# A change to a kernel

A Trainium2 kernel in Tile for eight cores. Each change is traced through the code before it is run; then its result is given, and at the end why.

## The inputs

From the reference program:

~~~python
kernel_name = 'mk_xattn_seq_d1_seqx_r2_9a43aa'
~~~

The reference program's inputs, by name, type and shape, before any split over the cores:

~~~text
x: bfloat16 [8, 512, 1024]
ctx_2048: bfloat16 [8, 512, 1024]
mask_Bx1xSxS2_ff0: bfloat16 [8, 1, 512, 512]
L0_xattn_Wq: bfloat16 [1024, 1024]
L0_xattn_bq: bfloat16 [1024]
L0_xattn_Wk: bfloat16 [1024, 256]
L0_xattn_bk: bfloat16 [256]
L0_xattn_Wv: bfloat16 [1024, 256]
L0_xattn_bv: bfloat16 [256]
L0_xattn_Wo: bfloat16 [1024, 1024]
L0_xattn_bo: bfloat16 [1024]
L0_xattn_gamma: bfloat16 [1024]
L0_xattn_beta: bfloat16 [1024]
~~~

## The kernel

This version passes the check below.

~~~python
import concourse.bass as bass
import concourse.tile as tile
from concourse import mybir
from concourse.libnrt import (
    PhysicalAddress,
    get_dma_mask_from_physical,
    logical_to_physical_core_id,
)
from concourse.masks import make_identity
from contextlib import ExitStack
F32 = mybir.dt.float32
BF16 = mybir.dt.bfloat16
ACT = mybir.ActivationFunctionType
ALU = mybir.AluOpType
AX = mybir.AxisListType
ENG = mybir.EngineType
CORES = ("core_a", "core_b", "hbm")
def input_shard_spec():
    return {
        "x": (CORES, None, None),
        "ctx_2048": (CORES, None, None),
        "mask_Bx1xSxS2_ff0": (CORES, None, None, None),
    }
def kernel(tc, ins, outs):
    nc = tc.nc
    out = outs[0]
    x = ins["x"]
    ctx = ins["ctx_2048"]
    mask = ins["mask_Bx1xSxS2_ff0"]
    Wq, bq = ins["L0_xattn_Wq"], ins["L0_xattn_bq"]
    Wk, bk = ins["L0_xattn_Wk"], ins["L0_xattn_bk"]
    Wv, bv = ins["L0_xattn_Wv"], ins["L0_xattn_bv"]
    Wo, bo = ins["L0_xattn_Wo"], ins["L0_xattn_bo"]
    gamma, beta = ins["L0_xattn_gamma"], ins["L0_xattn_beta"]
    SCALE = 1.0 / (32.0 ** 0.5)
    EPS = 1e-6
    es = ExitStack()
    with es:
        P1 = es.enter_context(tc.sbuf_pool(name="persist", bufs=1))
        WK = es.enter_context(tc.sbuf_pool(name="work", bufs=2))
        PT = es.enter_context(tc.sbuf_pool(name="ptp", bufs=10))
        PS_S = es.enter_context(tc.psum_pool(name="ps_s", bufs=5))
        PS_M = es.enter_context(tc.psum_pool(name="ps_m", bufs=3))
        xT = P1.tile([128, 8, 512], BF16, name="xT")
        cT = P1.tile([128, 8, 512], BF16, name="cT")
        wq = P1.tile([128, 8, 1024], BF16, name="wq")
        wk = P1.tile([128, 8, 256], BF16, name="wk")
        wv = P1.tile([128, 8, 256], BF16, name="wv")
        wo = P1.tile([128, 8, 1024], BF16, name="wo")
        qT = P1.tile([128, 8, 512], BF16, name="qT")
        kT = P1.tile([128, 2, 512], BF16, name="kT")
        v1 = P1.tile([128, 4, 8, 33], BF16, name="v1")
        em = P1.tile([128, 4, 512], BF16, name="em")
        xr = P1.tile([128, 4, 1024], BF16, name="xr")
        brow = P1.tile([10, 128], BF16, name="brow")
        bqk = P1.tile([128, 10], F32, name="bqk")
        bqt, bkt = bqk[:, 0:8], bqk[:, 8:10]
        bvb = P1.tile([128, 256], BF16, name="bvb")
        bob = P1.tile([128, 1024], BF16, name="bob")
        gab = P1.tile([128, 1024], BF16, name="gab")
        beb = P1.tile([128, 1024], BF16, name="beb")
        ident = P1.tile([128, 128], BF16, name="ident")
        recip = P1.tile([128, 4, 32], F32, name="recip")
        nhalf = P1.tile([128, 1], F32, name="nhalf")
        rmax = P1.tile([128, 4], F32, name="rmax")
        nmax = P1.tile([128, 4], F32, name="nmax")
        arena = P1.tile([128, 28, 1024], BF16, name="arena")
        wqr = arena[:, 0:8, :]
        mk = arena[:, 8:10, :].rearrange("p a n -> p (a n)").rearrange("p (c s) -> p c s", c=4)
        emn = arena[:, 10:12, :].rearrange("p a n -> p (a n)").rearrange("p (c s) -> p c s", c=4)
        make_identity(nc, ident[:])
        nc.vector.memset(nhalf[:], -0.5)
        nc.vector.memset(v1[:, :, :, 32:33], 1.0)
        def wview(W, c0, c1, b0=0, b1=8):
            return W[b0 * 128:b1 * 128, c0:c1].rearrange("(b p) n -> p b n", p=128)
        for a in range(2):
            nc.gpsimd.dma_start(
                out=brow[a * 4:a * 4 + 4, :].rearrange("j (g d) -> j g d", g=4),
                in_=bq[a * 512:(a + 1) * 512].rearrange("(g j d) -> j g d", g=4, j=4))
        nc.gpsimd.dma_start(out=brow[8:10, :], in_=bk.rearrange("(a r) -> a r", a=2))
        nc.sync.dma_start_transpose(out=cT[:, :, 0:256], in_=ctx[0, 0:256])
        nc.scalar.dma_start(out=wk[:, :, 0:128], in_=wview(Wk, 0, 128))
        nc.scalar.dma_start(out=wqr[:, 0:4, 0:512], in_=wview(Wq, 0, 512, 0, 4))
        nc.scalar.dma_start(out=wqr[:, 4:8, 0:512], in_=wview(Wq, 0, 512, 4, 8))
        nc.sync.dma_start_transpose(out=xT[:, :, 0:256], in_=x[0, 0:256])
        nc.scalar.dma_start(out=mk, in_=mask[0, 0].rearrange("(c p) s -> p c s", p=128))
        nc.sync.dma_start_transpose(out=cT[:, :, 256:512], in_=ctx[0, 256:512])
        nc.scalar.dma_start(out=wv[:], in_=wview(Wv, 0, 256))
        nc.scalar.dma_start(out=bvb[:], in_=bv[:].partition_broadcast(128))
        nc.scalar.dma_start(out=wk[:, :, 128:256], in_=wview(Wk, 128, 256))
        nc.sync.dma_start(out=wqr[:, :, 512:1024], in_=wview(Wq, 512, 1024))
        nc.sync.dma_start_transpose(out=xT[:, :, 256:512], in_=x[0, 256:512])
        nc.sync.dma_start(out=xr[:], in_=x[0].rearrange("(c p) n -> p c n", p=128))
        nc.sync.dma_start(out=bob[:], in_=bo[:].partition_broadcast(128))
        nc.sync.dma_start(out=wo[:], in_=wview(Wo, 0, 1024))
        nc.sync.dma_start(out=gab[:], in_=gamma[:].partition_broadcast(128))
        nc.sync.dma_start(out=beb[:], in_=beta[:].partition_broadcast(128))
        def misc(dt=F32, n=512):
            return PS_M.tile([128, n], dt, name="misc", tag="misc")
        def bias_prep():
            pb = misc(BF16, 1024)
            nc.tensor.transpose(pb[:, 0:10], brow[:], ident[0:10, 0:10])
            nc.vector.tensor_copy(out=bqk[:], in_=pb[:, 0:10])
        def mask_exp():
            nc.vector.tensor_reduce(out=rmax[:], in_=mk, op=ALU.max, axis=AX.X)
            nc.vector.tensor_scalar(out=nmax[:], in0=rmax[:], scalar1=-1.0, scalar2=None, op0=ALU.mult)
            for lc in range(4):
                nc.scalar.activation(emn[:, lc, :], mk[:, lc, :], ACT.Exp, bias=nmax[:, lc:lc + 1], scale=1.0)
        def mask_t(hf):
            pt = misc(BF16, 1024)
            for c2 in range(2):
                for lc in range(4):
                    c = hf * 2 + c2
                    nc.tensor.transpose(pt[:, (c2 * 4 + lc) * 128:(c2 * 4 + lc + 1) * 128],
                                        emn[:, lc, c * 128:(c + 1) * 128], ident[:])
            nc.vector.tensor_copy(out=em[:, hf * 2:hf * 2 + 2, :].rearrange("p c l -> p (c l)"), in_=pt[:])
        def perm_q(a, b2, eng):
            B = slice(b2 * 4, b2 * 4 + 4)
            src = wqr[:, B, a * 512:(a + 1) * 512].rearrange("p b (g j d) -> p b g j d", g=4, j=4)
            dst = wq[:, B, a * 512:(a + 1) * 512].rearrange("p b (j g d) -> p b g j d", g=4, j=4)
            for j in range(4):
                eng.tensor_copy(out=dst[:, :, :, j, :], in_=src[:, :, :, j, :])
        def evict_bias(dst, src, b, eng):
            if eng == "act":
                nc.scalar.activation(dst, src, ACT.Identity, bias=b, scale=1.0)
            else:
                nc.vector.tensor_scalar(out=dst, in0=src, scalar1=b, scalar2=None, op0=ALU.add)
        def proj_k(a, h, eng="dve"):
            H = slice(h * 256, h * 256 + 256)
            ps = misc()
            for b in range(8):
                nc.tensor.matmul(ps[:, 0:256], wk[:, b, a * 128:(a + 1) * 128], cT[:, b, H], start=b == 0, stop=b == 7)
            evict_bias(kT[:, a, H], ps[:, 0:256], bkt[:, a:a + 1], eng)
        def proj_q(a, j, h, eng="dve"):
            H = slice(h * 256, h * 256 + 256)
            ps = misc()
            for b in range(8):
                nc.tensor.matmul(ps[:, 0:256], wq[:, b, a * 512 + j * 128:a * 512 + (j + 1) * 128], xT[:, b, H],
                                 start=b == 0, stop=b == 7)
            evict_bias(qT[:, a * 4 + j, H], ps[:, 0:256], bqt[:, a * 4 + j:a * 4 + j + 1], eng)
        def proj_v(c):
            ps = misc()
            for b in range(8):
                nc.tensor.matmul(ps[:, 0:256], cT[:, b, c * 128:(c + 1) * 128], wv[:, b, :], start=b == 0, stop=b == 7)
            nc.vector.tensor_tensor(out=v1[:, c, :, 0:32], in0=ps[:, 0:256].rearrange("p (g d) -> p g d", d=32),
                                    in1=bvb[:].rearrange("p (g d) -> p g d", d=32), op=ALU.add)
        pts = {}
        def burst(lc, a, c):
            L = slice(lc * 128, (lc + 1) * 128)
            pt = PT.tile([128, 4, 512], BF16, name="pt", tag="pt")
            pts[lc, a, c] = pt
            sps = []
            for g in range(4):
                sp = PS_S.tile([128, 512], F32, name="sp", tag="sp")
                r = slice(32 * g, 32 * g + 32)
                nc.tensor.matmul(sp[:], kT[r, a, c * 128:(c + 1) * 128],
                                 qT[r, a * 4:a * 4 + 4, L], start=True, stop=True)
                sps.append(sp)
            for g in range(4):
                nc.scalar.activation(pt[:, g, :], sps[g][:], ACT.Exp, scale=SCALE)
            v = pt[:].rearrange("p g (j l) -> p (g j) l", j=4)
            e = em[:, c, L].unsqueeze(1).to_broadcast([128, 16, 128])
            eng = nc.gpsimd if c == 0 else nc.vector
            eng.tensor_tensor(out=v, in0=v, in1=e, op=ALU.mult)
        os_ = {}
        def pv(lc, a, gp):
            if a == 0 and gp == 0:
                os_[lc] = WK.tile([128, 1024], BF16, name="o", tag="o")
            o = os_[lc]
            ps = misc()
            for hh in range(8):
                g, j = gp * 2 + hh // 4, hh % 4
                for c in range(4):
                    nc.tensor.matmul(ps[:, hh * 33:hh * 33 + 33],
                                     pts[lc, a, c][:, g, j * 128:(j + 1) * 128], v1[:, c, a * 4 + g, :],
                                     start=c == 0, stop=c == 3)
            h0 = a * 16 + gp * 8
            pvv = ps[:, 0:264].rearrange("p (h e) -> p h e", e=33)
            nc.vector.reciprocal(recip[:, lc, h0:h0 + 8], pvv[:, :, 32])
            nc.vector.tensor_tensor(out=o[:, h0 * 32:(h0 + 8) * 32].rearrange("p (h d) -> p h d", d=32),
                                    in0=pvv[:, :, 0:32],
                                    in1=recip[:, lc, h0:h0 + 8].unsqueeze(2).to_broadcast([128, 8, 32]),
                                    op=ALU.mult)
        oTs, ys, sts = {}, {}, {}
        def otr(lc, a):
            if a == 0:
                oTs[lc] = WK.tile([128, 8, 128], BF16, name="oT", tag="oT")
            tp = misc(BF16, 1024)
            for b in range(4):
                nc.tensor.transpose(tp[:, b * 128:(b + 1) * 128],
                                    os_[lc][:, a * 512 + b * 128:a * 512 + (b + 1) * 128], ident[:])
            nc.vector.tensor_copy(out=oTs[lc][:, a * 4:a * 4 + 4, :].rearrange("p b l -> p (b l)"), in_=tp[:, 0:512])
        ops = {}
        def oproj(lc, n, b0, b1):
            N = slice(n * 512, (n + 1) * 512)
            if b0 == 0:
                ops[lc, n] = misc()
            ps = ops[lc, n]
            for b in range(b0, b1):
                nc.tensor.matmul(ps[:], oTs[lc][:, b, :], wo[:, b, N], start=b == 0, stop=b == 7)
            if b1 < 8:
                return
            if n == 0:
                ys[lc] = WK.tile([128, 1024], BF16, name="y", tag="y")
                sts[lc] = WK.tile([128, 2, 6], F32, name="st", tag="st")
            y, st = ys[lc], sts[lc]
            nc.vector.tensor_tensor(out=y[:, N], in0=ps[:], in1=xr[:, lc, N], op=ALU.add)
            nc.vector.bn_stats(out=st[:, n, :], in_=y[:, N])
            if n == 1:
                finish(lc)
        rank0 = {}
        def finish(lc):
            y, st = ys[lc], sts[lc]
            mv = WK.tile([128, 2], F32, name="mv", tag="mv")
            nc.vector.bn_aggr(out=mv[:], in_=st[:].rearrange("p a b -> p (a b)"))
            ve = WK.tile([128, 1], F32, name="ve", tag="ve")
            nc.vector.tensor_scalar(out=ve[:], in0=mv[:, 1:2], scalar1=EPS, scalar2=None, op0=ALU.add)
            rs = WK.tile([128, 1], F32, name="rs", tag="rs")
            nc.gpsimd.tensor_tensor(out=rs[:], in0=ve[:], in1=nhalf[:], op=ALU.pow)
            yo = WK.tile([128, 1024], BF16, name="yo", tag="yo")
            nc.vector.tensor_scalar(out=yo[:], in0=y[:], scalar1=mv[:, 0:1], scalar2=rs[:],
                                    op0=ALU.subtract, op1=ALU.mult)
            nc.vector.tensor_tensor(out=yo[:], in0=yo[:], in1=gab[:], op=ALU.mult)
            nc.vector.tensor_tensor(out=yo[:], in0=yo[:], in1=beb[:], op=ALU.add)
            send(lc, yo)
        coll = {}
        def send(lc, yo):
            cc = coll["cc"]
            sem = cc.sems[lc]
            R = slice(lc * 128, (lc + 1) * 128)
            for arm in tc.SwitchCoreId([ENG.Pool, ENG.SP], n=256):
                rank = arm.logical % 8
                root = logical_to_physical_core_id(arm.logical - rank, arm.node_id_4, trn_type="TRN2")
                if rank != 0:
                    pa = PhysicalAddress.from_phys(root, node_id=arm.node_id_4)
                    slot = (rank - 1) * 4 + lc
                    cc.remote_dma(
                        arena[:, slot, :], yo[:], remote_sem=sem, pid=pa.pnc, routing_id=pa.rid,
                        dma_engine_mask=get_dma_mask_from_physical(arm.pa.phys, root))
                else:
                    inc = 0
                    for r in range(1, 8):
                        src = logical_to_physical_core_id(arm.logical + r, arm.node_id_4, trn_type="TRN2")
                        inc += bin(get_dma_mask_from_physical(src, root)).count("1")
                    av = arena[:].rearrange("p (r c) n -> p r c n", c=4)[:, :, lc, :]
                    if lc == 0:
                        cc.wait_entry_barrier(synchronizes=[arena[:]])
                    nc.sync.dma_start(out=out[0, R, :], in_=yo[:])
                    cc.wait_inc(sem, inc, acquire=[av])
                    nc.sync.dma_start(out=out[1:8, R, :].rearrange("r p f -> p r f"), in_=av)
        units = [(0, 0), (1, 0), (0, 1), (1, 1), (2, 0), (2, 1), (3, 0), (3, 1)]
        bursts = [(lc, a, c) for lc, a in units for c in range(4)]
        work = []
        def add(cost, after, f, *args):
            work.append((cost, after, f, args))
        for c in range(4):
            add(1.1, 0, proj_v, c)
        add(1.1, 0, proj_k, 1, 0)
        add(1.1, 0, proj_k, 1, 1)
        for j in range(4):
            add(1.1, 0, proj_q, 1, j, 0)
        for gp in range(2):
            add(0.85, 5, pv, 0, 0, gp)
        for gp in range(2):
            add(0.85, 9, pv, 1, 0, gp)
        for j in range(4):
            add(1.1, 0, proj_q, 0, j, 1)
        for gp in range(2):
            add(0.85, 13, pv, 0, 1, gp)
        add(0.3, 14, otr, 0, 0)
        for j in range(2):
            add(1.1, 0, proj_q, 1, j, 1)
        add(0.3, 14, otr, 0, 1)
        for n in range(2):
            add(2.1, 15, oproj, 0, n, 0, 8)
        for j in range(2, 4):
            add(1.1, 0, proj_q, 1, j, 1)
        for gp in range(2):
            add(0.85, 17, pv, 1, 1, gp)
        add(0.3, 18, otr, 1, 0)
        for gp in range(2):
            add(0.85, 21, pv, 2, 0, gp)
        add(0.3, 18, otr, 1, 1)
        for n in range(2):
            add(2.1, 19, oproj, 1, n, 0, 8)
        for gp in range(2):
            add(0.85, 25, pv, 2, 1, gp)
        add(0.3, 25, otr, 2, 0)
        add(0.3, 26, otr, 2, 1)
        for n in range(2):
            add(2.1, 26, oproj, 2, n, 0, 8)
        for gp in range(2):
            add(0.85, 29, pv, 3, 0, gp)
        add(0.3, 30, otr, 3, 0)
        for n in range(2):
            add(1.05, 30, oproj, 3, n, 0, 4)
        for gp in range(2):
            add(0.85, 32, pv, 3, 1, gp)
        add(0.3, 32, otr, 3, 1)
        for n in range(2):
            add(1.05, 32, oproj, 3, n, 4, 8)
        with tc.manual_schedule(engines={ENG.PE}):
            for b2 in range(2):
                perm_q(0, b2, nc.vector)
            bias_prep()
            proj_k(0, 0)
            mask_exp()
            for j in range(4):
                proj_q(0, j, 0, "act" if j % 2 else "dve")
            proj_k(0, 1)
            mask_t(0)
            mask_t(1)
            burst(*bursts[0])
            for b2 in range(2):
                perm_q(1, b2, nc.vector)
            for lc in range(4):
                nc.gpsimd.tensor_tensor(out=xr[:, lc, :], in0=xr[:, lc, :], in1=bob[:], op=ALU.add)
            coll["cc"] = es.enter_context(
                tc.collective(replica_groups=[list(range(8))], shared_outs=[arena[:]], sems=4))
            total = sum(w[0] for w in work)
            done, wi = 0.0, 0
            for k in range(1, 33):
                target = total * k / 32.0
                while wi < len(work) and (k == 32 or (done < target and work[wi][1] <= k - 1)):
                    cost, after, f, args = work[wi]
                    f(*args)
                    done += cost
                    wi += 1
                if k < 32:
                    burst(*bursts[k])
~~~

## The check

Each version is built for the chip and then run in the instruction-level simulator with its race detector on. The run must end, and the outputs must be finite and agree with the reference within bounds. A version can fail by a data race, a semaphore race, a deadlock, NaN or inf, wrong values, a read of memory that it has not written, or a refusal by the build. The simulator fills memory that was never written with NaN and refuses most reads of bytes that still belong to an earlier tile. Tile gives a tile its slot at its first write; tiles of one tag take their slots in the order in which the code first writes them, while other ready work may be reordered; a deadlock over slots is found when the kernel is built.

## Change 1, to the kernel above

~~~diff
--- before.py
+++ after.py
@@ -79,15 +79,15 @@
                 in_=bq[a * 512:(a + 1) * 512].rearrange("(g j d) -> j g d", g=4, j=4))
         nc.gpsimd.dma_start(out=brow[8:10, :], in_=bk.rearrange("(a r) -> a r", a=2))
         nc.sync.dma_start_transpose(out=cT[:, :, 0:256], in_=ctx[0, 0:256])
-        nc.scalar.dma_start(out=wk[:, :, 0:128], in_=wview(Wk, 0, 128))
-        nc.scalar.dma_start(out=wqr[:, 0:4, 0:512], in_=wview(Wq, 0, 512, 0, 4))
-        nc.scalar.dma_start(out=wqr[:, 4:8, 0:512], in_=wview(Wq, 0, 512, 4, 8))
-        nc.sync.dma_start_transpose(out=xT[:, :, 0:256], in_=x[0, 0:256])
-        nc.scalar.dma_start(out=mk, in_=mask[0, 0].rearrange("(c p) s -> p c s", p=128))
+        nc.scalar.dma_start(out=wk[:], in_=wview(Wk, 0, 256))
         nc.sync.dma_start_transpose(out=cT[:, :, 256:512], in_=ctx[0, 256:512])
         nc.scalar.dma_start(out=wv[:], in_=wview(Wv, 0, 256))
         nc.scalar.dma_start(out=bvb[:], in_=bv[:].partition_broadcast(128))
-        nc.scalar.dma_start(out=wk[:, :, 128:256], in_=wview(Wk, 128, 256))
+        nc.scalar.dma_start(out=wqr[:, 0:4, 0:512], in_=wview(Wq, 0, 512, 0, 4))
+        nc.scalar.dma_start(out=wqr[:, 4:8, 0:512], in_=wview(Wq, 0, 512, 4, 8))
+        nc.sync.dma_start_transpose(out=xT[:, :, 0:128], in_=x[0, 0:128])
+        nc.sync.dma_start(out=mk, in_=mask[0, 0].rearrange("(c p) s -> p c s", p=128))
+        nc.sync.dma_start_transpose(out=xT[:, :, 128:256], in_=x[0, 128:256])
         nc.sync.dma_start(out=wqr[:, :, 512:1024], in_=wview(Wq, 512, 1024))
         nc.sync.dma_start_transpose(out=xT[:, :, 256:512], in_=x[0, 256:512])
         nc.sync.dma_start(out=xr[:], in_=x[0].rearrange("(c p) n -> p c n", p=128))
@@ -95,15 +95,19 @@
         nc.sync.dma_start(out=wo[:], in_=wview(Wo, 0, 1024))
         nc.sync.dma_start(out=gab[:], in_=gamma[:].partition_broadcast(128))
         nc.sync.dma_start(out=beb[:], in_=beta[:].partition_broadcast(128))
+        tail = []
         def misc(dt=F32, n=512):
+            if tail:
+                return PS_S.tile([128, n], dt, name="spt", tag="sp")
             return PS_M.tile([128, n], dt, name="misc", tag="misc")
         def bias_prep():
             pb = misc(BF16, 1024)
             nc.tensor.transpose(pb[:, 0:10], brow[:], ident[0:10, 0:10])
             nc.vector.tensor_copy(out=bqk[:], in_=pb[:, 0:10])
-        def mask_exp():
+        def mask_max():
             nc.vector.tensor_reduce(out=rmax[:], in_=mk, op=ALU.max, axis=AX.X)
             nc.vector.tensor_scalar(out=nmax[:], in0=rmax[:], scalar1=-1.0, scalar2=None, op0=ALU.mult)
+        def mask_exp():
             for lc in range(4):
                 nc.scalar.activation(emn[:, lc, :], mk[:, lc, :], ACT.Exp, bias=nmax[:, lc:lc + 1], scale=1.0)
         def mask_t(hf):
@@ -114,12 +118,16 @@
                     nc.tensor.transpose(pt[:, (c2 * 4 + lc) * 128:(c2 * 4 + lc + 1) * 128],
                                         emn[:, lc, c * 128:(c + 1) * 128], ident[:])
             nc.vector.tensor_copy(out=em[:, hf * 2:hf * 2 + 2, :].rearrange("p c l -> p (c l)"), in_=pt[:])
-        def perm_q(a, b2, eng):
+        def perm_q(a, b2, engs):
             B = slice(b2 * 4, b2 * 4 + 4)
             src = wqr[:, B, a * 512:(a + 1) * 512].rearrange("p b (g j d) -> p b g j d", g=4, j=4)
             dst = wq[:, B, a * 512:(a + 1) * 512].rearrange("p b (j g d) -> p b g j d", g=4, j=4)
             for j in range(4):
-                eng.tensor_copy(out=dst[:, :, :, j, :], in_=src[:, :, :, j, :])
+                if engs[j] == "act":
+                    nc.scalar.copy(dst[:, :, :, j, :], src[:, :, :, j, :])
+                else:
+                    eng = nc.vector if engs[j] == "dve" else nc.gpsimd
+                    eng.tensor_copy(out=dst[:, :, :, j, :], in_=src[:, :, :, j, :])
         def evict_bias(dst, src, b, eng):
             if eng == "act":
                 nc.scalar.activation(dst, src, ACT.Identity, bias=b, scale=1.0)
@@ -131,13 +139,22 @@
             for b in range(8):
                 nc.tensor.matmul(ps[:, 0:256], wk[:, b, a * 128:(a + 1) * 128], cT[:, b, H], start=b == 0, stop=b == 7)
             evict_bias(kT[:, a, H], ps[:, 0:256], bkt[:, a:a + 1], eng)
-        def proj_q(a, j, h, eng="dve"):
-            H = slice(h * 256, h * 256 + 256)
-            ps = misc()
-            for b in range(8):
-                nc.tensor.matmul(ps[:, 0:256], wq[:, b, a * 512 + j * 128:a * 512 + (j + 1) * 128], xT[:, b, H],
-                                 start=b == 0, stop=b == 7)
-            evict_bias(qT[:, a * 4 + j, H], ps[:, 0:256], bqt[:, a * 4 + j:a * 4 + j + 1], eng)
+        qps = {}
+        def proj_q(lc, a, j0, j1):
+            L = slice(lc * 128, (lc + 1) * 128)
+            if j0 == 0:
+                qps[lc, a] = misc()
+            ps = qps[lc, a]
+            for j in range(j0, j1):
+                for b in range(8):
+                    nc.tensor.matmul(ps[:, j * 128:(j + 1) * 128],
+                                     wq[:, b, a * 512 + j * 128:a * 512 + (j + 1) * 128], xT[:, b, L],
+                                     start=b == 0, stop=b == 7)
+            if j1 == 4:
+                nc.vector.tensor_tensor(out=qT[:, a * 4:a * 4 + 4, L],
+                                        in0=ps[:].rearrange("p (j l) -> p j l", j=4),
+                                        in1=bqt[:, a * 4:a * 4 + 4].unsqueeze(2).to_broadcast([128, 4, 128]),
+                                        op=ALU.add)
         def proj_v(c):
             ps = misc()
             for b in range(8):
@@ -158,7 +175,9 @@
                 sps.append(sp)
             for g in range(4):
                 nc.scalar.activation(pt[:, g, :], sps[g][:], ACT.Exp, scale=SCALE)
-            v = pt[:].rearrange("p g (j l) -> p (g j) l", j=4)
+        def mult(lc, a, c):
+            L = slice(lc * 128, (lc + 1) * 128)
+            v = pts[lc, a, c][:].rearrange("p g (j l) -> p (g j) l", j=4)
             e = em[:, c, L].unsqueeze(1).to_broadcast([128, 16, 128])
             eng = nc.gpsimd if c == 0 else nc.vector
             eng.tensor_tensor(out=v, in0=v, in1=e, op=ALU.mult)
@@ -250,81 +269,73 @@
                     nc.sync.dma_start(out=out[1:8, R, :].rearrange("r p f -> p r f"), in_=av)
         units = [(0, 0), (1, 0), (0, 1), (1, 1), (2, 0), (2, 1), (3, 0), (3, 1)]
         bursts = [(lc, a, c) for lc, a in units for c in range(4)]
-        work = []
-        def add(cost, after, f, *args):
-            work.append((cost, after, f, args))
-        for c in range(4):
-            add(1.1, 0, proj_v, c)
-        add(1.1, 0, proj_k, 1, 0)
-        add(1.1, 0, proj_k, 1, 1)
-        for j in range(4):
-            add(1.1, 0, proj_q, 1, j, 0)
-        for gp in range(2):
-            add(0.85, 5, pv, 0, 0, gp)
-        for gp in range(2):
-            add(0.85, 9, pv, 1, 0, gp)
-        for j in range(4):
-            add(1.1, 0, proj_q, 0, j, 1)
-        for gp in range(2):
-            add(0.85, 13, pv, 0, 1, gp)
-        add(0.3, 14, otr, 0, 0)
-        for j in range(2):
-            add(1.1, 0, proj_q, 1, j, 1)
-        add(0.3, 14, otr, 0, 1)
-        for n in range(2):
-            add(2.1, 15, oproj, 0, n, 0, 8)
-        for j in range(2, 4):
-            add(1.1, 0, proj_q, 1, j, 1)
-        for gp in range(2):
-            add(0.85, 17, pv, 1, 1, gp)
-        add(0.3, 18, otr, 1, 0)
-        for gp in range(2):
-            add(0.85, 21, pv, 2, 0, gp)
-        add(0.3, 18, otr, 1, 1)
-        for n in range(2):
-            add(2.1, 19, oproj, 1, n, 0, 8)
-        for gp in range(2):
-            add(0.85, 25, pv, 2, 1, gp)
-        add(0.3, 25, otr, 2, 0)
-        add(0.3, 26, otr, 2, 1)
-        for n in range(2):
-            add(2.1, 26, oproj, 2, n, 0, 8)
-        for gp in range(2):
-            add(0.85, 29, pv, 3, 0, gp)
-        add(0.3, 30, otr, 3, 0)
-        for n in range(2):
-            add(1.05, 30, oproj, 3, n, 0, 4)
-        for gp in range(2):
-            add(0.85, 32, pv, 3, 1, gp)
-        add(0.3, 32, otr, 3, 1)
-        for n in range(2):
-            add(1.05, 32, oproj, 3, n, 4, 8)
-        with tc.manual_schedule(engines={ENG.PE}):
-            for b2 in range(2):
-                perm_q(0, b2, nc.vector)
+        pos = {u: i for i, u in enumerate(units)}
+        items = []
+        done_at = {}
+        def item(key, cost, deps, first, due, f, *args):
+            items.append((key, cost, deps, first, due, f, args))
+        for u, (lc, a) in enumerate(units):
+            if u > 0:
+                for jh in range(2):
+                    item(("q", lc, a, jh), 1.05, [("q", lc, a, 0)] if jh else [], 0, 4 * u - 1,
+                         proj_q, lc, a, 2 * jh, 2 * jh + 2)
+            for gp in range(2):
+                item(("pv", lc, a, gp), 0.85, [], 4 * u + 5, 99, pv, lc, a, gp)
+            item(("t", lc, a), 0.3, [("pv", lc, a, 0), ("pv", lc, a, 1)], 0, 99, otr, lc, a)
+        for lc in range(4):
+            for n in range(2):
+                for h in range(2):
+                    item(("o", lc, n, h), 1.05, [("t", lc, h)] + ([("o", lc, n, 0)] if h else []) +
+                         ([("o", lc, 0, 1)] if n and lc < 3 else []), 0, 99, oproj, lc, n, h * 4, h * 4 + 4)
+        def run(it, slot):
+            items.remove(it)
+            done_at[it[0]] = slot
+            it[5](*it[6])
+        with tc.manual_schedule(engines={ENG.PE, ENG.DVE, ENG.Activation, ENG.Pool}):
             bias_prep()
-            proj_k(0, 0)
+            for h in range(2):
+                for a in range(2):
+                    proj_k(a, h)
+            perm_q(0, 0, ["dve"] * 4)
+            for c in range(4):
+                proj_v(c)
+            perm_q(0, 1, ["dve", "act", "dve", "act"])
+            proj_q(0, 0, 0, 4)
+            burst(*bursts[0])
+            mask_max()
             mask_exp()
-            for j in range(4):
-                proj_q(0, j, 0, "act" if j % 2 else "dve")
-            proj_k(0, 1)
+            burst(*bursts[1])
             mask_t(0)
             mask_t(1)
-            burst(*bursts[0])
+            mult(*bursts[0])
             for b2 in range(2):
-                perm_q(1, b2, nc.vector)
+                perm_q(1, b2, ["pool", "pool", "pool", "pool"])
             for lc in range(4):
                 nc.gpsimd.tensor_tensor(out=xr[:, lc, :], in0=xr[:, lc, :], in1=bob[:], op=ALU.add)
             coll["cc"] = es.enter_context(
                 tc.collective(replica_groups=[list(range(8))], shared_outs=[arena[:]], sems=4))
-            total = sum(w[0] for w in work)
-            done, wi = 0.0, 0
-            for k in range(1, 33):
-                target = total * k / 32.0
-                while wi < len(work) and (k == 32 or (done < target and work[wi][1] <= k - 1)):
-                    cost, after, f, args = work[wi]
-                    f(*args)
-                    done += cost
-                    wi += 1
-                if k < 32:
-                    burst(*bursts[k])
+            total = sum(it[1] for it in items) - 4.2
+            spent = 0.0
+            for k in range(1, 32):
+                target = total * k / 31.0
+                while True:
+                    ready = [it for it in items if it[3] <= k
+                             and all(d in done_at and (done_at[d] < k or d[0] == "q") for d in it[2])]
+                    urgent = [it for it in ready if it[4] <= k + 1]
+                    opened = sum(1 for kk in done_at if kk[0] in "qo" and kk[-1] == 0 and kk[:-1] + (1,) not in done_at)
+                    if opened >= (1 if k < 28 else 2):
+                        urgent = [it for it in urgent if it[0][0] not in "qo" or it[0][-1]]
+                        ready = [it for it in ready if it[0][0] not in "qo" or it[0][-1]]
+                    if not urgent and (spent >= target or not ready):
+                        break
+                    pick = min(urgent or ready, key=lambda it: (
+                        it[4] - 8 if it[0][0] == "q" and it[4] < k + 6 else
+                        {"pv": 0, "t": 1, "o": 2, "q": 3}[it[0][0]] + 40, it[4]))
+                    spent += pick[1]
+                    run(pick, k)
+                mult(*bursts[k])
+                if k < 31:
+                    burst(*bursts[k + 1])
+            tail.append(1)
+            while items:
+                run(items[0], 99)
~~~

### Trace

1. Hunks in order.
 - Loads: `wk` becomes one DMA, `mk` moves to `nc.sync`, `xT[:, :, 0:256]` splits into two 128-column transposes.
 - `misc()`: once `tail` is non-empty it draws from `PS_S`, tag "sp" (5 slots), not `PS_M` (3 slots).
 - `mask_exp` is split into `mask_max` and `mask_exp`.
 - `perm_q` takes an engine per j, ACT and Pool among them.
 - `proj_q` now covers one `lc`, four j in one bank, opened at j0=0 and evicted at j1=4.
 - `burst` loses its multiply, which becomes `mult`.
 - The work list becomes `items` with dependencies. `manual_schedule` now covers PE, DVE, ACT and Pool.

2. Loads. Is every byte still written? `wk[:]` gets `wview(Wk, 0, 256)`, shape [128,8,256]. `xT` is filled by 0:128, 128:256 and 256:512. `cT` has both halves. `wqr` has 0:4 and 4:8 of the low columns and all blocks of 512:1024. The transposes are all issued from `nc.sync`, so there is one transposing stream, which the Trainium skill's DMA page treats as safe. 128 rows is a multiple of 16 and the destination offset of 256 bytes is a multiple of 32. Coverage is complete.

3. `perm_q`. Operands are [128,4,4,32] bf16 in SBUF, legal for `nc.scalar.copy` and `nc.gpsimd.tensor_copy`, and no PSUM is touched by Pool. `engs` has four entries in each call. All of `wq` for a=0 is written before `proj_q(0, 0, 0, 4)`, and for a=1 before the loop.

4. `proj_q` accumulation. Four groups share a bank, each with `start=b == 0`. Does a later start destroy an earlier sum? The PSUM page of the Trainium skill says a start clears bits, not data. Group j completes b=0..7 before j+1 starts, so finished columns keep their sums. Other work between halves uses other tiles, hence other banks. The eviction has one PSUM input, `ps` as [128,4,128], and an SBUF F32 broadcast of `bqt[:, a*4:a*4+4]`; output `qT[:, a*4:a*4+4, L]` has the same shape. Legal.

5. Prologue order. `bias_prep` writes `bqk` before the first `evict_bias`. `proj_k` writes all of `kT` and `proj_v` all of `v1[..., 0:32]`; the ones column is still memset. `burst(bursts[0])` reads `kT` and unit 0's `qT`, both written. `mask_max`, `mask_exp`, `mask_t(0)`, `mask_t(1)` precede `mult(*bursts[0])`. Every `misc` tile here is consumed in its own call except the `proj_q` one, which closes in its single call.

6. Is each unit's `qT` emitted before its first burst? Burst 4u is emitted at the end of k=4u-1, and an open "o" item can block new q items, so the picker must be run. Costs total 14.7+13.6+2.4+16.8 = 47.5; less 4.2 is 43.3, or 1.397 per slot. Write Qu for both q halves of unit u.
 - k=1: Q1 both (2.10). k=2: Q2 first half (3.15). k=3: Q2 second (4.20 against 4.19). k=4: Q3 both (6.30).
 - k=5: pv of unit 0, first. k=6: its second, then Q4 first half (9.05). k=7: t(0,0), Q4 second (10.40).
 - k=8: o(0,0,0) opens (11.45). k=9: pv unit 1. k=10: t(1,0) (13.45), then `opened` is 1, so Q5 is filtered out. k=11, 12: nothing ready.
 - k=13: pv unit 2. k=14: t(0,1). k=15: o(0,0,1) closes (16.50), Q5 both (18.60), o(1,0,0) opens (19.65).

7. Continuing.
 - k=16: nothing. k=17: pv unit 3. k=18: t(1,1). k=19: o(1,0,1), Q6 both, o(0,1,0) (25.85).
 - k=20: o(0,1,1) with `finish(0)`, o(1,1,0). k=21: pv unit 4. k=22: t(2,0), o(1,1,1) with `finish(1)`.
 - k=23: Q7 both. k=24: o(2,0,0). k=25, 26: pv unit 5. k=27: t(2,1). k=28: o(2,0,1).
 - k=29: pv unit 6, o(2,1,0). k=30: t(3,0), o(2,1,1). k=31: o(3,0,0), o(3,1,0).
 Q1..Q7 finish at 1, 3, 4, 7, 15, 19, 23 against limits 3, 7, 11, 15, 19, 23, 27. The blocking seen at k=10 does not make any q late.

8. `pt` slots (10). Burst b is emitted at k=b-1 and needs burst b-10 released. The tightest burst for unit u is 4u+10 at k=4u+9. Units 0..5 finish pv at 6, 9, 13, 17, 21, 26; the limits are 9, 13, 17, 21, 25, 29. Released earlier in program order each time, so four in-order engines cannot wait on a later instruction here.

9. Are multiplies before their pv? `mult(*bursts[k])` runs at slot k; unit u's last is 4u+3 and its pv starts at 4u+5. For unit 7, `first` is 33, so pv falls after `mult(*bursts[31])`. All 32 bursts get one multiply.

10. Pairs of two slots. `o` for lc=2 is first written at k=21, after t(0,1) at 14; lc=3 at 29, after t(1,1) at 18. `oT` for lc=2 is written at k=22, after its predecessor's last reader o(0,1,1) at 20; lc=3 at 30, after o(1,1,1) at 22. `y` is first written at 15, 19, 28 and in the tail; `finish(0)` and `finish(1)` are at 20 and 22. No in-order cycle appears.

11. `misc` slots (3). At most one open bank below k=28, two at k=31. All other users write and evict inside one call, so a free slot remains. Tail: pv(3,1,0), pv(3,1,1), t(3,1), o(3,0,1), o(3,1,1) in list order. The tail's new tiles come from "sp", whose burst tiles are all read by earlier ACT instructions; [128,1024] bf16 and [128,512] F32 both take 2 KiB. The two open o banks stay in `PS_M`. `finish(3)` follows n=0's `ys[3]`.

12. Collective. Could a peer write `arena` while `wqr`, `mk` or `emn` is still read? All such reads (`perm_q` on Pool included, `mask_t`) are written before `tc.collective(... shared_outs=[arena[:]])`. `finish` runs in order 0, 1, 2, 3, so semaphore use per lc is unaltered. The pow on Pool and the DVE steps around it follow program order. Peers do not need rank 0's later work, so a rank 0 wait on them ends. How `SwitchCoreId` behaves under a manual Pool order is not printed; nothing shown forbids it.

13. Weighing. No certain fault was found. The riskiest new access is the burst's read of `qT` under the `opened` limit; it is closed by Q5, Q6, Q7 being emitted at k=15, 19, 23, four slots ahead each. The remaining doubt is the manual order on Pool around the switch. The forecast is a pass.

Verdict before the run: it passes the check (chance of passing: 82 in 100).

### Result

The version passed the check.

## Why change 1 passed

A near version deadlocked:

~~~text
concourse.bass_interp.DeadlockException: Deadlock detected!
Tile misc_874 (needed by I-875, InstMatmult from kernel.py::190) is waiting for a slot of tag 'misc' (without tag= or offset=, a tile's tag is its name) of pool 'ps_m' (bufs=3); all of that tag's slots are held by misc_665, misc_807, misc_843.
If the tiles on a line above must be live at the same time, raise bufs= for their tag or give some of them another tag.
Core 0, ins I-876, InstMatmult from kernel.py::190 deadlocked waiting for instruction I-875, InstMatmult from kernel.py::190 to start in instruction I-876
[cut]
~~~

From that version to this one:

~~~diff
--- before.py
+++ after.py
@@ -96,5 +96,8 @@
         nc.sync.dma_start(out=gab[:], in_=gamma[:].partition_broadcast(128))
         nc.sync.dma_start(out=beb[:], in_=beta[:].partition_broadcast(128))
+        tail = []
         def misc(dt=F32, n=512):
+            if tail:
+                return PS_S.tile([128, n], dt, name="spt", tag="sp")
             return PS_M.tile([128, n], dt, name="misc", tag="misc")
         def bias_prep():
@@ -320,4 +323,8 @@
                              and all(d in done_at and (done_at[d] < k or d[0] == "q") for d in it[2])]
                     urgent = [it for it in ready if it[4] <= k + 1]
+                    opened = sum(1 for kk in done_at if kk[0] in "qo" and kk[-1] == 0 and kk[:-1] + (1,) not in done_at)
+                    if opened >= (1 if k < 28 else 2):
+                        urgent = [it for it in urgent if it[0][0] not in "qo" or it[0][-1]]
+                        ready = [it for it in ready if it[0][0] not in "qo" or it[0][-1]]
                     if not urgent and (spent >= target or not ready):
                         break
@@ -330,4 +337,5 @@
                 if k < 31:
                     burst(*bursts[k + 1])
+            tail.append(1)
             while items:
                 run(items[0], 99)
~~~

The weak place is the three slots of tag `misc`. A half-done `proj_q` or `oproj` keeps its bank until its second half, and PE runs in the written order. With three banks open, a fourth tile's first matmul waits for a slot that only later PE matmuls can lead to freeing.

The `opened` count prevents this. While as many pairs are open as the limit allows (`1 if k < 28 else 2`), no new first half of a "q" or "o" item is picked. One misc slot, or two before `k = 28`, therefore stays free for calls that evict their own tile.

The near version lacks that filter, and also the `tail` switch, which acts only after the loop and so has no part in a deadlock at k=13. Its picker, run by hand, opens `o(0,0,0)` at k=8, the first half for unit 5 at k=10 and `o(1,0,0)` at k=11. At k=12 it closes unit 5 and opens unit 6. At k=13 it picks unit 2's `pv`, a fourth tile. That fits the message: `misc_874` waits while `misc_665`, `misc_807` and `misc_843` hold every slot of `ps_m`. The message places the waiting matmul at `kernel.py::190`, which by line count in the near version is the matmul of `pv`. Which open bank each of the three holders is remains inferred from the hand run, since the message gives only their names.

The deciding rule is slots taken at first write under a fixed PE order. The message shows it together with `bufs=3` in the code. The kernel before the change ran each projection's eight matmuls and its eviction in one call, apart from the last `oproj` pair.

On a chip. No chip run of this version is shown, and a pass in the simulator leaves that open.

The trace in hindsight. The forecast was right. Step 11 decided it: "At most one open bank below k=28, two at k=31", which the recount of the picker confirms. Steps 6 and 7 recount correctly: the costs sum to 47.5, 43.3 over 31 slots gives 1.397, and Q5, Q6 and Q7 finish at 15, 19 and 23. The finish and limit lists of step 8 also hold. 

Step 13 named the `qT` read as the riskiest access, though the near run shows the slot count was the edge. Step 12 rested on unprinted behaviour of `SwitchCoreId` under a manual Pool order; the pass settles that doubt for the simulator only.

To carry over. When a change splits an accumulation into halves that a scheduler may separate, run the picker by hand and count the banks open at each slot against `bufs`, leaving one for every call that needs a tile in between.
